# A change to a kernel

A Trainium2 kernel in raw Bass. Each change is traced through the code before it is run; then its result is given, and at the end why.

## The kernel

This version passes the check below. Parts that the changes do not touch are left out, as marked.

~~~python
from contextlib import ExitStack
import concourse.bass as bass
from concourse import mybir
ALU = mybir.AluOpType
ACT = mybir.ActivationFunctionType
AX = mybir.AxisListType.X
F32 = mybir.dt.float32
F32R = mybir.dt.float32r
BF16 = mybir.dt.bfloat16
U32 = mybir.dt.uint32
P = 128
HALF = 512
# ... lines 13 to 18 left out
def wait(eng, sem, value):
    if isinstance(value, int) and value <= 0:
        return
    eng.wait_ge(sem, value)
def flamingo_gated_layer(nc, x, ctx, mask, g_xattn, g_ffn, Wq, bq, Wk, bk, Wv, bv, W2, scale, scale1, out):
    B, C, T = x.shape
    S = ctx.shape[2]
    HEADS, D = 16, C // 16
    CB = C // P
    QH = P // D
    QUADS = C // P
    NQ = B * QUADS
    SJ = S // P
    TH = T // HALF
    TC = HALF // P
    KC = T // P
    INV_SQRT_D = 1.0 / float(D) ** 0.5
# ... lines 36 to 43 stand in the diff
    kx_scr = nc.dram_tensor("kx_scr", [2, B, QUADS, S], F32, kind="Internal").ap()
    tm_scr = nc.dram_tensor("tm_scr", [B, QUADS, T], F32, kind="Internal").ap()
    ctxs = ExitStack()
    with ctxs:
        def sem(name, stack=ctxs):
            return stack.enter_context(nc.semaphore(name))
        def sb(name, shape, dt, stack=ctxs):
            return stack.enter_context(nc.sbuf_tensor(name, shape, dt))
# ... lines 52 to 55 left out
        ones = sb("ones", [P, D], F32)
        neg_half = sb("neg_half", [P, CB], F32)
        w2q = sb("w2q", [P, KC, T], BF16)
# ... lines 59 to 63 left out
        def f8_step(step, y, big, q, isnan):
# ... lines 65 to 70 left out
            if step == 3:
                return nc.vector.tensor_tensor(q, y, big, ALU.subtract)
# ... lines 73 to 75 left out
        with ExitStack() as st:
            w_names = ("k", "v", "q")
            w_hi = {w: sb(f"w_hi_{w}", [P, CB, C], F32R, st) for w in w_names}
            w_lo = {w: sb(f"w_lo_{w}", [P, CB, C], F32R, st) for w in w_names}
            bias_q = sb("bias_q", [P, CB], F32, st)
            bias_k = sb("bias_k", [P, CB], F32, st)
            bias_v = sb("bias_v", [P, C], F32, st)
            sm_cols = sb("sm_cols", [P, B * SJ], F32, st)
            bank = [pb(f"bank{i}", [P, HALF], F32, st) for i in range(8)]
            with ExitStack() as su:
                w_nat = sb("w_nat", [P, 3, CB, C], F32, su)
                m_nat = sb("m_nat", [B * SJ, P], F32, su)
                m_rows = sb("m_rows", [B, T], F32, su)
                qx = sb("qx", [B, 2, T], F32R, su)
                kx = sb("kx", [B, 2, S], F32R, su)
# ... lines 91 to 99 left out
                hi_done = sem("hi_done", su)
                lo_done = sem("lo_done", su)
# ... lines 102 to 106 left out
                with nc.Block() as block:
                    @block.sync
                    def _(sp):
# ... lines 110 to 114 left out
                        for r in range(2):
                            for q in range(QUADS):
                                sp.dma_start(qx_scr[r, :, q, :], qx[:, r, :].bitcast(F32)).then_inc(stored, 16)
                                sp.dma_start(kx_scr[r, :, q, :], kx[:, r, :].bitcast(F32)).then_inc(stored, 16)
                        for q in range(QUADS):
                            sp.dma_start(tm_scr[:, q, :], m_rows[:, :]).then_inc(stored, 16)
                        wait(sp, stored, 16 * 5 * QUADS)
# ... lines 122 to 130 left out
                    def _(act):
                        act.dma_start(bias_k[:, :], bk.rearrange("(a p) -> p a", p=P), allow_slow_non_contiguous=True).then_inc(bias_loaded, 16)
                        act.dma_start(bias_q[:, :], bq.rearrange("(a p) -> p a", p=P), allow_slow_non_contiguous=True).then_inc(bias_loaded, 16)
                        act.dma_start(bias_v[:, :], bv.partition_broadcast(P)).then_inc(bias_loaded, 16)
                        for n, g in enumerate((g_xattn, g_ffn, scale, scale1)):
                            act.dma_start(gl[:, n:n + 1], g.partition_broadcast(P)).then_inc(gates_loaded, 16)
                        wait(act, gates_loaded, 64)
                        act.activation(gt[:, 0:2], gl[:, 0:2], ACT.Tanh).then_inc(tanh_done, 1)
                        for n, w in enumerate(w_names):
                            for cb in range(CB):
                                i = n * CB + cb
                                wait(act, w_turned, i + 1)
                                act.activation(w_hi[w][:, cb], bank[i % 6][:, :], ACT.Copy).then_inc(hi_done, 1)
                        wait(act, bias_loaded, 48)
                    @block.tensor
                    def _(pe):
                        wait(pe, ident_done, 2)
                        for n in range(3):
                            wait(pe, w_loaded[n], 16)
                            for cb in range(CB):
                                i = n * CB + cb
                                wait(pe, lo_done, i - 5)
# ... lines 153 to 157 left out
                        nc.tensor.transpose(bank[7][:, 0:B * SJ], m_nat[:, :], ident_f[0:B * SJ, 0:B * SJ]).then_inc(m_turned, 1)
                    @block.vector
                    def _(dve):
# ... lines 161 to 168 left out
                        for n, w in enumerate(w_names):
                            for cb in range(CB):
                                i = n * CB + cb
                                wait(dve, hi_done, i + 1)
                                nc.vector.tensor_tensor(w_lo[w][:, cb], bank[i % 6][:, :], w_hi[w][:, cb].bitcast(F32),
                                                        ALU.subtract).then_inc(lo_done, 1)
                        wait(dve, m_turned, 1)
                        chain(nc.vector.tensor_copy(sm_cols[:, :], bank[7][:, 0:B * SJ]))
                        chain(nc.vector.tensor_scalar(qx[:, 0, :], m_rows[:, :], -NEG_Q, None, ALU.mult))
                        nc.vector.tensor_scalar(qx[:, 1, :], m_rows[:, :], 1.0, NEG_Q, ALU.subtract, ALU.mult).then_inc(extra_done, 1)
                        nc.vector.tensor_scalar(kx[:, 0, :], m_rows[:, :], 1.0, -NEG_K, ALU.subtract, ALU.mult).then_inc(extra_done, 1)
# ... lines 180 to 187 left out
            with ExitStack() as pr:
                c_raw = sb("c_raw", [P, CB, S], F32, pr)
                x_raw = sb("x_raw", [P, CB, T], F32, pr)
                c_hi = sb("c_hi", [P, CB, S], F32R, pr)
                c_lo = sb("c_lo", [P, CB, S], F32R, pr)
                xn = x_raw
                x_hi = sb("x_hi", [P, CB, T], F32R, pr)
                x_lo = sb("x_lo", [P, CB, T], F32R, pr)
                m_b = sb("m_b", [P, T], F32, pr)
                m_bs = sb("m_bs", [P, T], F32, pr)
                stats = sb("stats", [P, CB, 2, 6], F32, pr)
                mv = sb("mv", [P, CB, 2], F32, pr)
                sm_now = sb("sm_now", [P, SJ], F32, pr)
                credit = sb("credit", [P, 1], F32, pr)
                W2B = KC // B
                w2f = sb("w2f", [P, W2B, T], F32, pr)
                w2big = sb("w2big", [P, T], F32, pr)
                w2nan = sb("w2nan", [P, T], BF16, pr)
                w2_loaded = sem("w2_loaded", pr)
                w2_chain = sem("w2_chain", pr)
                w2_done = sem("w2_done", pr)
                ve = sb("ve", [P, CB], F32, pr)
# ... lines 210 to 215 stand in the diff
                chi_done = sem("chi_done", pr)
                clo_done = sem("clo_done", pr)
                xhi_done = sem("xhi_done", pr)
                xlo_done = sem("xlo_done", pr)
                xn_done = sem("xn_done", pr)
                stats_done = sem("stats_done", pr)
                ve_done = sem("ve_done", pr)
                rstd_done = sem("rstd_done", pr)
                sm_set = sem("sm_set", pr)
                mbs_done = sem("mbs_done", pr)
# ... lines 226 to 232 stand in the diff
                G = 2 * GK + GV
                def run(eng, batch):
                    batch(0, True)
                    if B > 2:
                        with eng.Fori(1, B - 1) as b:
                            batch(b, True)
                    batch(B - 1, False)
                with nc.Block() as block:
                    @block.gpsimd
                    def _(pool):
# ... lines 243 to 248 stand in the diff
                        def batch(b, more):
# ... lines 250 to 269 stand in the diff
                            wait(act, clo_done, b * CB)
                            for cb in range(CB):
                                act.dma_start(c_raw[:, cb], ctx[b, cb * P:(cb + 1) * P, :]).then_inc(c_loaded[cb], 16)
                        def load_x(b):
                            wait(act, xlo_done, b * CB)
                            for cb in range(CB):
                                act.dma_start(x_raw[:, cb], x[b, cb * P:(cb + 1) * P, :]).then_inc(x_loaded[cb], 16)
                        def load_w2(b):
                            wait(act, w2_done, b)
                            act.dma_start(w2f[:, :, :], W2[bass.ds(b * (W2B * P), W2B * P), :].rearrange("(a p) n -> p a n", p=P)).then_inc(w2_loaded, 16)
                        def split_ctx(b):
                            wait(act, group_done, b * G - GK)
# ... lines 282 to 287 stand in the diff
                            wait(act, group_done, b * G)
# ... lines 289 to 294 stand in the diff
                                nc.scalar.activation(stage[:, g % STG], stage[:, g % STG], ACT.Copy,
                                                     scale=sm_now[:, j:j + 1]).then_inc(v_masked, 1)
                            if more:
# ... lines 298 to 303 stand in the diff
                        split_ctx(0)
                        run(act, batch)
                    @block.tensor
                    def _(pe):
                        def batch(b, more):
                            for g in range(G):
                                ready, hi, lo = (clo_done, c_hi, c_lo) if g < GK + GV else (xlo_done, x_hi, x_lo)
                                wait(pe, evacuated, b * G + g + 1 - NB)
                                acc = bank[g % NB][:, :]
                                for cb in range(CB):
                                    if g in (0, GK + GV):
                                        wait(pe, ready, b * CB + cb + 1)
                                    if GK <= g < GK + GV:
                                        j = g - GK
                                        s = slice(j * P, (j + 1) * P)
                                        pairs = ((hi[:, cb, s], w_hi["v"][:, cb]), (lo[:, cb, s], w_hi["v"][:, cb]),
                                                 (hi[:, cb, s], w_lo["v"][:, cb]))
                                    else:
                                        w, gg = ("k", g) if g < GK else ("q", g - GK - GV)
                                        o = slice((gg // 2) * P, (gg // 2 + 1) * P)
                                        s = slice((gg % 2) * HALF, (gg % 2 + 1) * HALF)
                                        pairs = ((w_hi[w][:, cb, o], hi[:, cb, s]), (w_lo[w][:, cb, o], hi[:, cb, s]),
                                                 (w_hi[w][:, cb, o], lo[:, cb, s]))
# ... lines 327 to 329 left out
                                last.then_inc(group_done, 1)
                        run(pe, batch)
                    @block.vector
                    def _(dve):
                        def low_ctx(b):
                            for cb in range(CB):
                                wait(dve, chi_done, b * CB + cb + 1)
                                nc.vector.tensor_tensor(c_lo[:, cb], c_raw[:, cb], c_hi[:, cb].bitcast(F32),
# ... lines 338 to 344 stand in the diff
                            else:
                                bias, m, gg = (bias_k, m_b, g) if g < GK else (bias_q, m_bs, g - GK - GV)
                                s = slice((gg % 2) * HALF, (gg % 2 + 1) * HALF)
                                nc.vector.scalar_tensor_tensor(to, acc, bias[:, gg // 2:gg // 2 + 1], m[:, s],
                                                               ALU.add, ALU.mult).then_inc(evacuated, 1)
                        def round_w2(b):
                            wait(dve, w2_loaded, 16 * (b + 1))
                            for a in range(W2B):
                                wf = w2f[:, a]
                                q = w2q[:, bass.ds(b * W2B + a, 1), :].rearrange("p a n -> p (a n)")
# ... lines 355 to 361 left out
                        def batch(b, more):
                            for cb in range(CB):
                                wait(dve, x_loaded[cb], 16 * (b + 1))
                                for h in range(2):
                                    nc.vector.bn_stats(stats[:, cb, h], x_raw[:, cb, h * HALF:(h + 1) * HALF]).then_inc(stats_done, 1)
                            wait(dve, v_masked, b * GV)
                            wait(dve, stats_done, 3 * CB * b + 2 * CB)
                            nc.vector.tensor_copy(sm_now[:, :], sm_cols[:, bass.ds(b * SJ, SJ)]).then_inc(sm_set, 1)
# ... lines 370 to 374 left out
                            for cb in range(CB):
                                nc.vector.tensor_scalar(xn[:, cb], x_raw[:, cb], mv[:, cb, 0:1], rstd[:, cb:cb + 1],
                                                        ALU.subtract, ALU.mult).then_inc(xn_done, 1)
                            wait(dve, m_loaded, 16 * (b + 1))
                            wait(dve, evacuated, b * G)
                            nc.vector.tensor_scalar(m_bs[:, :], m_b[:, :], INV_SQRT_D, None, ALU.mult).then_inc(mbs_done, 1)
                            for g in range(GK // 2):
                                evacuate(b, g)
                            for cb in range(CB):
                                wait(dve, xhi_done, b * CB + cb + 1)
                                nc.vector.tensor_tensor(x_lo[:, cb], xn[:, cb], x_hi[:, cb].bitcast(F32),
                                                        ALU.subtract).then_inc(xlo_done, 1)
                            for g in range(GK // 2, GK + GV // 2):
                                evacuate(b, g)
                            round_w2(b)
                            for g in range(GK + GV // 2, GK + GV):
# ... lines 391 to 394 left out
                            for g in range(GK + GV, G):
                                evacuate(b, g)
                        low_ctx(0)
                        run(dve, batch)
        with ExitStack() as at:
            NSLOT = 2 * SJ * QH
            KX, KS = 98, 100
            PR = 4
            XLEAD = 24
            k_st = [sb(f"k_st{i}", [P, QH, S], F32R, at) for i in range(2)]
            q_st = [sb(f"q_st{i}", [P, TH, QH, HALF], F32R, at) for i in range(2)]
# ... lines 406 to 417 stand in the diff
            max_rows = sb("max_rows", [2 * QH * TC, P], F32R, at)
            o_raw = sb("o_raw", [P, TH, HALF], F32, at)
            den = sb("den", [P, HALF], F32, at)
            den_c = sb("den_c", [P, HALF // 32], F32, at)
            inv_c = sb("inv_c", [P, HALF // 32], F32, at)
            tm_c = sb("tm_c", [P, TH, HALF // 32], F32, at)
            inv_b = sb("inv_b", [P, TH, HALF], F32, at)
            res = [sb(f"res{i}", [P, T], F32, at) for i in range(2)]
            y = sb("y", [P, T], F32, at)
            big = sb("big", [P, T], F32, at)
            y8 = sb("y8", [P, T], BF16, at)
            isnan = sb("isnan", [P, T], BF16, at)
# ... lines 430 to 432 left out
            ve2 = sb("ve2", [P, 1], F32, at)
            rs2 = sb("rs2", [P, 1], F32, at)
            rss = sb("rss", [P, 1], F32, at)
            s_bank = [pb(f"s_bank{i}", [P, HALF], F32, at) for i in range(2)]
            x_bank = [pb(f"x_bank{i}", [P, HALF], F32, at) for i in range(2)]
            o_bank = pb("o_bank", [P, HALF], F32, at)
            d_bank = pb("d_bank", [P, HALF], F32, at)
            m_bank = pb("m_bank", [P, HALF], F32, at)
# ... lines 441 to 449 stand in the diff
            max_done = sem("max_done", at)
            negmax_done = sem("negmax_done", at)
            max_turned = sem("max_turned", at)
            max_copied = sem("max_copied", at)
            max_set = sem("max_set", at)
            scores_ready = sem("scores_ready", at)
            exp_done = sem("exp_done", at)
            pair_done = sem("pair_done", at)
            pv_done = sem("pv_done", at)
            den_done = sem("den_done", at)
            o_copied = sem("o_copied", at)
            den_copied = sem("den_copied", at)
            den_moved = sem("den_moved", at)
            inv_done = sem("inv_done", at)
            inv_moved = sem("inv_moved", at)
            inv_spread = sem("inv_spread", at)
            tm_loaded = sem("tm_loaded", at)
            res_loaded = sem("res_loaded", at)
            norm_done = sem("norm_done", at)
            rs2_done = sem("rs2_done", at)
            y8_turned = sem("y8_turned", at)
            y8_copied = sem("y8_copied", at)
# ... lines 472 to 478 stand in the diff
            def maxima_at(n, k):
                return (n + 1, 1, k - XLEAD) if k >= XLEAD else (n, 0, k + NSLOT - XLEAD)
            def tile_of_max(i):
                return i // 32, i % 32 // 8, i % 8 // 2, i % 2
            def run(eng, period):
                for n in range(-2, 2):
                    period(n, n % 2)
                with eng.Fori(1, NQ // 2 - 1) as i:
                    period(2 * i, 0)
                    period(2 * i + 1, 1)
                for n in range(NQ - 2, NQ + 2):
                    period(n, n % 2)
            with nc.Block() as block:
                @block.tensor
                def _(pe):
# ... lines 494 to 500 stand in the diff
                    def scores_for_max(m, p, i):
                        th, h, tc, sh = tile_of_max(i)
                        if i == 0:
                            wait(pe, stacked, 16 * STACK_DMAS * (m + 1))
                        wait(pe, max_done, NSLOT * m + i - 1)
                        nc.tensor.matmul(x_bank[i % 2][:, :], q_st[p][0:KX, th, h, tc * P:(tc + 1) * P],
                                         k_st[p][0:KX, h, sh * HALF:(sh + 1) * HALF],
                                         start=True, stop=True).then_inc(x_ready, 1)
                    def times_v(m, p, c):
                        th, j = c // SJ, c % SJ
                        if c == 0:
                            wait(pe, v_loaded, 16 * (m + 1))
                        if j == 0:
                            wait(pe, o_copied, 2 * m + th)
                        wait(pe, exp_done, NSLOT * m + QH * (c + 1))
                        for h in range(QH):
                            last = nc.tensor.matmul(o_bank[D * h:D * (h + 1), :], v_t[p][:, j, D * h:D * (h + 1)],
                                                    probs[:, c % PR, h, :], start=(j == 0), stop=(j == SJ - 1))
                        last.then_inc(pv_done, 1)
                    def denominators(m, r):
                        th, i = r // 4, r % 4
                        if i == 0:
                            wait(pe, den_copied, 2 * m + th)
                        wait(pe, pair_done, SJ * m + r + 1)
                        for h in range(QH):
                            last = nc.tensor.matmul(d_bank[D * h:D * (h + 1), :], ones[:, :], pair_sum[:, r % 2, h, :],
# ... lines 527 to 540 left out
                    def ffn(m, half, kc):
# ... lines 542 to 544 left out
                        last = nc.tensor.matmul(f_bank[:, :], y8_t[:, kc, :], w2q[:, kc, half * HALF:(half + 1) * HALF],
# ... lines 546 to 548 left out
                    def period(n, p):
                        for k in range(NSLOT):
                            if real(n):
                                scores(n, p, k)
                            m, odd, i = maxima_at(n, k)
                            if real(m):
                                scores_for_max(m, (p + odd) % 2, i)
                            if k % 4 == 0:
                                if k >= 8 and real(n):
                                    times_v(n, p, (k - 8) // 4)
                                if k < 8 and real(n - 1):
                                    times_v(n - 1, 1 - p, 14 + k // 4)
                            if k % 8 == 2:
                                if k >= 18 and real(n):
                                    denominators(n, (k - 18) // 8)
                                if k < 18 and real(n - 1):
                                    denominators(n - 1, 6 + k // 8)
                            if k == 27 and real(n):
                                turn_max(n, 1)
                            if k == 59 and real(n + 1):
                                turn_max(n + 1, 0)
                            if k == 54 and real(n - 1):
                                turn_y8(n - 1)
                            if 2 <= k < 2 + KC and real(n - 2):
                                ffn(n - 2, 0, k - 2)
                            if 13 <= k < 13 + KC and real(n - 2):
# ... lines 575 to 577 left out
                def _(act):
                    def exp(n, k):
                        c, h = k // QH, k % QH
                        if h == 0:
                            wait(act, pv_done, 2 * SJ * n + c - PR + 1)
                            wait(act, pair_done, SJ * n + c // 2 - PR // 2 + 1)
                        wait(act, scores_ready, NSLOT * n + k + 1)
                        nc.scalar.activation(probs[:, c % PR, h, :], s_bank[k % 2][:, :], ACT.Exp).then_inc(exp_done, 1)
                    def copy_o(m, th):
                        wait(act, pv_done, 2 * SJ * m + SJ * (th + 1))
                        wait(act, norm_done, NORM_STEPS * (m - 1) + 1)
# ... lines 589 to 610 stand in the diff
                                exp(n, k)
                            if k == 5 and real(n - 1):
                                copy_o(n - 1, 1)
                            if k == 12 and real(n - 1):
                                copy_den(n - 1, 1)
                            if k == 28 and real(n):
                                copy_max(n, 1)
                            if k == 37 and real(n):
# ... lines 619 to 626 stand in the diff
                                copy_max(n + 1, 0)
                    run(act, period)
                @block.vector
                def _(dve):
                    def maximum(m, i):
                        th, h, tc, sh = tile_of_max(i)
                        if i % 32 == 0:
                            wait(dve, negmax_done, 3 * (2 * m + th - 1))
                        wait(dve, x_ready, NSLOT * m + i + 1)
                        at = h * TC + tc
                        nc.vector.tensor_reduce(part_max[:, th, sh, at:at + 1], x_bank[i % 2][:, :], AX,
                                                ALU.max).then_inc(max_done, 1)
                    def negate_max(m, th):
                        done = 3 * (2 * m + th)
                        wait(dve, max_done, NSLOT * m + 32 * (th + 1))
                        wait(dve, negmax_done, done)
                        nc.vector.tensor_tensor(row_max[:, :], part_max[:, th, 0], part_max[:, th, 1], ALU.max).then_inc(negmax_done, 1)
                        wait(dve, negmax_done, done + 1)
                        wait(dve, max_turned, 2 * m + th)
                        R = QH * TC
                        nc.vector.tensor_scalar(neg_max[:, 0:R], row_max[:, :], -1.0, None, ALU.mult).then_inc(negmax_done, 1)
                        wait(dve, negmax_done, done + 2)
                        nc.vector.scalar_tensor_tensor(neg_max[:, R:2 * R], row_max[:, :], -1.0, neg_max[:, 0:R].bitcast(F32),
# ... lines 650 to 660 stand in the diff
                        x1 = res[p]
                        if step != 4:
# ... lines 663 to 669 stand in the diff
                            wait(dve, res_loaded, 16 * (m + 1))
                            ins = nc.vector.tensor_tensor(x1[:, :], x1[:, :], y[:, :], ALU.add)
                        elif step in (2, 3):
                            ins = nc.vector.bn_stats(st2[:, step - 2], x1[:, (step - 2) * HALF:(step - 1) * HALF])
                        elif step == 4:
                            ins = nc.vector.bn_aggr(mv2[:, :], st2[:, :, :])
                        elif step == 5:
                            wait(dve, rs2_done, m)
                            ins = nc.vector.tensor_scalar(ve2[:, :], mv2[:, 1:2], EPS, None, ALU.add)
                        elif step == 6:
                            wait(dve, rs2_done, m + 1)
                            ins = nc.vector.tensor_tensor(rss[:, :], rs2[:, :], scl[:, :], ALU.mult)
                        elif step == 7:
                            ins = nc.vector.tensor_scalar(y[:, :], x1[:, :], mv2[:, 0:1], rss[:, 0:1], ALU.subtract, ALU.mult)
# ... lines 684 to 688 left out
                    def add_ffn(m, p, half):
                        s = slice(half * HALF, (half + 1) * HALF)
                        wait(dve, ffn_done, 2 * m + half + 1)
                        nc.vector.scalar_tensor_tensor(res[p][:, s], f_bank[:, :], g2[:, 0:1], res[p][:, s], ALU.mult,
# ... lines 693 to 695 left out
                    def period(n, p):
                        for k in range(NSLOT):
                            m, odd, i = maxima_at(n, k)
                            if NORM_AT.get(k) == 4 and real(n - 1):
                                wait(dve, norm_done, NORM_STEPS * (n - 1) + 4)
                            if real(m):
                                maximum(m, i)
                            if k == 11 and real(n - 2):
                                add_ffn(n - 2, p, 0)
                            if k == 16 and real(n - 1):
                                invert(n - 1, 1)
                            if k == 22 and real(n - 2):
                                add_ffn(n - 2, p, 1)
                            if k == 23 and real(n):
                                negate_max(n, 1)
                            if k == 48 and real(n):
                                invert(n, 0)
                            if k == 55 and real(n + 1):
                                negate_max(n + 1, 0)
                            if k in NORM_AT and real(n - 1):
                                norm(n - 1, 1 - p, NORM_AT[k])
                    run(dve, period)
                @block.gpsimd
                def _(pool):
                    def add_pair(n, r):
                        wait(pool, exp_done, NSLOT * n + 2 * QH * (r + 1))
# ... lines 722 to 731 stand in the diff
                                add_pair(n, r)
# ... lines 733 to 740 stand in the diff
                    nc.gpsimd.memset(neg_max[:, :].bitcast(F32), 0.0).then_inc(init_done, 1)
                    run(pool, period)
                @block.sync
                def _(sp):
                    qx_q = qx_scr.rearrange("r b q t -> r (b q) t")
                    kx_q = kx_scr.rearrange("r b q t -> r (b q) t")
                    tm_q = tm_scr.rearrange("b q t -> (b q) t")
# ... lines 748 to 792 stand in the diff
                    def store(m, p):
                        wait(sp, ffn_added, 2 * (m + 1))
                        sp.dma_start(out_rows[bass.ds(m * P, P), :], res[p][:, :]).then_inc(out_stored, 16)
                    def period(n, p):
# ... lines 797 to 804 stand in the diff
                        if real(n):
                            load_tm(n)
                        if real(n - 2):
                            store(n - 2, p)
                        if real(n):
                            set_max(n, 1, p)
                            load_res(n, p)
                            move_den(n, 0)
                            move_inv(n, 0)
                        if real(n + 1):
# ... lines 815 to 820 left out
def kernel(**inputs):
# ... lines 822 to 827 left out
    for name in _INS:
        a = _np.ascontiguousarray(inputs[name])
        arrays[f"in_{name}_dram"] = a
        args.append(nc.dram_tensor(f"in_{name}_dram", a.shape, _mybir.dt.from_np(a.dtype), kind="ExternalInput").ap())
    shape = arrays["in_x_dram"].shape
    args.append(nc.dram_tensor("out_0_dram", shape, _mybir.dt.float32, kind="ExternalOutput").ap())
# ... lines 834 to 836 left out
~~~

## The check

Each version is built for the chip and then run in the instruction-level simulator with its race detector on. The run must end, and the outputs must be finite and agree with the reference within bounds. A version can fail by a data race, a semaphore race, a deadlock, NaN or inf, wrong values, a read of memory that it has not written, or a refusal by the build. The simulator fills memory that was never written with NaN and refuses most reads of bytes that still belong to an earlier tile. The race detector takes semaphore waits and drains, with what follows from them, as order. Queue order serves between TensorE's matmuls and transposes, except in the row-tile case below; on another engine it does not order a compute instruction's write after an earlier compute instruction's read, whatever the distance. It also counts as data races, when nothing orders them, two engines on one PSUM bank and 32-partition quadrant, reads included; two matmuls from different row tiles of one tiling mode into one bank and quadrant; and two Pool instructions in which different Q7 cores both read or both write the same 16 partitions, the cores being counted from each operand's start partition. A wait on an engine's compute instruction covers its earlier compute instructions. Most reads of SBUF or PSUM bytes last written under another tensor's name are refused, padding included.

## Change 1, to the kernel above

~~~diff
--- before.py
+++ after.py
@@ -36,8 +36,8 @@
     assert (C, T, S, D, TH) == (512, 1024, 1024, 32, 2)
     x_rows = x.rearrange("b c t -> (b c) t")
     out_rows = out.rearrange("b c t -> (b c) t")
-    q_scr = nc.dram_tensor("q_scr", [B * C, T], F32, kind="Internal").ap()
-    k_scr = nc.dram_tensor("k_scr", [B * C, S], F32, kind="Internal").ap()
+    q_scr = nc.dram_tensor("q_scr", [2, B * C, T], F32, kind="Internal").ap()
+    k_scr = nc.dram_tensor("k_scr", [2, B * C, S], F32, kind="Internal").ap()
     v_scr = nc.dram_tensor("v_scr", [NQ, S, P], F32, kind="Internal").ap()
     inv_scr = nc.dram_tensor("inv_scr", [TH, QH, HALF], F32, kind="Internal").ap()
     qx_scr = nc.dram_tensor("qx_scr", [2, B, QUADS, T], F32, kind="Internal").ap()
@@ -210,6 +210,8 @@
                 rstd = sb("rstd", [P, CB], F32, pr)
                 STG = 4
                 stage = sb("stage", [P, STG, HALF], F32, pr)
+                stage_hi = sb("stage_hi", [P, 2, HALF], F32R, pr)
+                stage_lo = sb("stage_lo", [P, 2, HALF], F32R, pr)
                 c_loaded = [sem(f"c_loaded{i}", pr) for i in range(CB)]
                 x_loaded = [sem(f"x_loaded{i}", pr) for i in range(CB)]
                 m_loaded = sem("m_loaded", pr)
@@ -226,7 +228,10 @@
                 group_done = sem("group_done", pr)
                 evacuated = sem("evacuated", pr)
                 v_masked = sem("v_masked", pr)
-                stage_stored = [sem(f"stage_stored{i}", pr) for i in range(STG)]
+                v_stored = [sem(f"v_stored{i}", pr) for i in range(STG)]
+                qk_hi = sem("qk_hi", pr)
+                qk_lo = sem("qk_lo", pr)
+                qk_stored = [sem(f"qk_stored{i}", pr) for i in range(2)]
                 NB = len(bank)
                 GK = CB * 2
                 GV = SJ
@@ -243,6 +248,12 @@
                         def batch(b, more):
                             wait(pool, ve_done, b + 1)
                             nc.gpsimd.tensor_tensor(rstd[:, :], ve[:, :], neg_half[:, :], ALU.pow).then_inc(rstd_done, 1)
+                            for e in range(2 * GK):
+                                wait(pool, qk_hi, b * 2 * GK + e + 1)
+                                wait(pool, qk_stored[e % 2], 32 * (b * GK + e // 2))
+                                g = e if e < GK else e + GV
+                                nc.gpsimd.tensor_tensor(stage_lo[:, e % 2], stage[:, g % STG], stage_hi[:, e % 2].bitcast(F32),
+                                                        ALU.subtract).then_inc(qk_lo, 1)
                         run(pool, batch)
                     @block.sync
                     def _(sp):
@@ -250,20 +261,24 @@
                             wait(sp, evacuated, b * G)
                             sp.dma_start(m_b[:, :], mask[b, 0, :].partition_broadcast(P)).then_inc(m_loaded, 16)
                             for g in range(G):
-                                src = stage[:, g % STG]
                                 if GK <= g < GK + GV:
                                     j = g - GK
                                     wait(sp, v_masked, b * GV + j + 1)
                                     dst = v_scr[bass.ds(b * QUADS, QUADS), j * P:(j + 1) * P, :].rearrange("q s d -> s q d")
-                                    src = src.rearrange("p (q d) -> p q d", q=QUADS)
-                                else:
-                                    wait(sp, evacuated, b * G + g + 1)
-                                    to, gg = (k_scr, g) if g < GK else (q_scr, g - GK - GV)
-                                    dst = to[bass.ds(b * C + (gg // 2) * P, P), (gg % 2) * HALF:(gg % 2 + 1) * HALF]
-                                sp.dma_start(dst, src).then_inc(stage_stored[g % STG], 16)
+                                    src = stage[:, g % STG].rearrange("p (q d) -> p q d", q=QUADS)
+                                    sp.dma_start(dst, src).then_inc(v_stored[g % STG], 16)
+                                    continue
+                                to, gg, e = (k_scr, g, g) if g < GK else (q_scr, g - GK - GV, g - GV)
+                                s = slice((gg % 2) * HALF, (gg % 2 + 1) * HALF)
+                                wait(sp, qk_lo, b * 2 * GK + e + 1)
+                                for part, src in ((0, stage_hi), (1, stage_lo)):
+                                    sp.dma_start(to[part, bass.ds(b * C + (gg // 2) * P, P), s],
+                                                 src[:, e % 2].bitcast(F32)).then_inc(qk_stored[e % 2], 16)
                         run(sp, batch)
                         for i in range(STG):
-                            wait(sp, stage_stored[i], 16 * B * (G // STG))
+                            wait(sp, v_stored[i], 16 * B * (GV // STG))
+                        for i in range(2):
+                            wait(sp, qk_stored[i], 32 * B * GK)
                     @block.scalar
                     def _(act):
                         def load_ctx(b):
@@ -282,6 +297,11 @@
                             for cb in range(CB):
                                 wait(act, c_loaded[cb], 16 * (b + 1))
                                 nc.scalar.activation(c_hi[:, cb], c_raw[:, cb], ACT.Copy).then_inc(chi_done, 1)
+                        def high(b, g):
+                            e = g if g < GK else g - GV
+                            wait(act, evacuated, b * G + g + 1)
+                            wait(act, qk_stored[e % 2], 32 * (b * GK + e // 2))
+                            nc.scalar.activation(stage_hi[:, e % 2], stage[:, g % STG], ACT.Copy).then_inc(qk_hi, 1)
                         def batch(b, more):
                             if more:
                                 load_ctx(b + 1)
@@ -289,6 +309,8 @@
                             for cb in range(CB):
                                 wait(act, xn_done, b * CB + cb + 1)
                                 nc.scalar.activation(x_hi[:, cb], xn[:, cb], ACT.Copy).then_inc(xhi_done, 1)
+                            for g in range(GK):
+                                high(b, g)
                             for g in range(GK, GK + GV):
                                 j = g - GK
                                 wait(act, evacuated, b * G + g + 1)
@@ -298,6 +320,8 @@
                                 load_x(b + 1)
                                 load_w2(b + 1)
                                 split_ctx(b + 1)
+                            for g in range(GK + GV, G):
+                                high(b, g)
                         load_ctx(0)
                         load_x(0)
                         load_w2(0)
@@ -338,7 +362,10 @@
                                                         ALU.subtract).then_inc(clo_done, 1)
                         def evacuate(b, g):
                             wait(dve, group_done, b * G + g + 1)
-                            wait(dve, stage_stored[g % STG], 16 * (b * (G // STG) + g // STG))
+                            if GK <= g - STG < GK + GV:
+                                wait(dve, v_stored[g % STG], 16 * (b * (GV // STG) + (g - STG - GK) // STG + 1))
+                            else:
+                                wait(dve, qk_lo, b * 2 * GK + (g - STG if g < GK + STG else g - STG - GV) + 1)
                             acc, to = bank[g % NB][:, :], stage[:, g % STG]
                             if GK <= g < GK + GV:
                                 nc.vector.tensor_tensor(to, acc, bias_v[:, :], ALU.add).then_inc(evacuated, 1)
@@ -406,12 +433,6 @@
             probs = sb("probs", [P, PR, QH, HALF], F32, at)
             pair_sum = sb("pair_sum", [P, 2, QH, HALF], F32, at)
             v_t = [sb(f"v_t{i}", [P, SJ, P], F32, at) for i in range(2)]
-            k_raw = sb("k_raw", [P, S], F32, at)
-            q_raw = sb("q_raw", [P, T], F32, at)
-            k_hi = sb("k_hi", [P, S], F32R, at)
-            k_lo = sb("k_lo", [P, S], F32R, at)
-            q_hi = sb("q_hi", [P, T], F32R, at)
-            q_lo = sb("q_lo", [P, T], F32R, at)
             part_max = sb("part_max", [P, TH, 2, QH * TC], F32, at)
             row_max = sb("row_max", [P, QH * TC], F32, at)
             neg_max = sb("neg_max", [P, P], F32R, at)
@@ -441,9 +462,6 @@
             f_bank = pb("f_bank", [P, HALF], F32, at)
             f_bank_b = f_bank[:, :].bitcast(BF16)
             init_done = sem("init_done", at)
-            raw_loaded = sem("raw_loaded", at)
-            hi_done = sem("split_hi_done", at)
-            lo_done = sem("split_lo_done", at)
             stacked = sem("stacked", at)
             v_loaded = sem("v_loaded", at)
             x_ready = sem("x_ready", at)
@@ -472,7 +490,7 @@
             ffn_done = sem("ffn_done", at)
             ffn_added = sem("ffn_added", at)
             out_stored = sem("out_stored", at)
-            STACK_DMAS = 8 * QH
+            STACK_DMAS = 4 + 4 * TH
             NORM_STEPS = 14
             def real(n):
                 return not isinstance(n, int) or 0 <= n < NQ
@@ -494,7 +512,7 @@
                     def scores(n, p, k):
                         th, j, h = k // 32, k % 32 // QH, k % QH
                         if j == 0 and h == 0:
-                            wait(pe, max_set, 32 * (2 * n + th + 1))
+                            wait(pe, max_set, 16 * (2 * n + th + 1))
                         wait(pe, exp_done, NSLOT * n + k - 1)
                         nc.tensor.matmul(s_bank[k % 2][:, :], k_st[p][0:KS, h, j * P:(j + 1) * P],
                                          q_st[p][0:KS, th, h, :], start=True, stop=True).then_inc(scores_ready, 1)
@@ -589,22 +607,16 @@
                         nc.scalar.activation(o_raw[:, th], o_bank[:, :], ACT.Copy).then_inc(o_copied, 1)
                     def copy_den(m, th):
                         wait(act, den_done, SJ * m + 4 * (th + 1))
-                        wait(act, den_moved, 16 * QH * (2 * m + th))
+                        wait(act, den_moved, 16 * (2 * m + th))
                         nc.scalar.activation(den[:, :], d_bank[:, :], ACT.Copy).then_inc(den_copied, 1)
                     def copy_max(m, th):
                         wait(act, max_turned, 2 * m + th + 1)
-                        wait(act, max_set, 32 * (2 * m + th))
+                        wait(act, max_set, 16 * (2 * m + th))
                         nc.scalar.activation(max_rows[:, :], m_bank[0:2 * QH * TC, 0:P], ACT.Copy).then_inc(max_copied, 1)
                     def copy_y8(m):
                         wait(act, y8_turned, m + 1)
                         wait(act, ffn_done, 2 * m)
                         nc.scalar.activation(y8_t[:, :, :].rearrange("p k m -> p (k m)"), f_bank_b, ACT.Copy).then_inc(y8_copied, 1)
-                    def split_hi(m, what):
-                        if what == 0:
-                            wait(act, raw_loaded, 32 * (m + 1))
-                            wait(act, stacked, 16 * STACK_DMAS * m)
-                        hi, raw = ((k_hi, k_raw), (q_hi, q_raw))[what]
-                        nc.scalar.activation(hi[:, :], raw[:, :], ACT.Copy).then_inc(hi_done, 1)
                     def period(n, p):
                         for k in range(NSLOT):
                             if real(n):
@@ -619,8 +631,6 @@
                                 copy_o(n, 0)
                             if k == 44 and real(n):
                                 copy_den(n, 0)
-                            if k in (47, 50) and real(n + 2):
-                                split_hi(n + 2, (k - 47) // 3)
                             if k == 55 and real(n - 1):
                                 copy_y8(n - 1)
                             if k == 60 and real(n + 1):
@@ -650,11 +660,11 @@
                                                        ALU.mult, ALU.subtract).then_inc(negmax_done, 1)
                     def invert(m, th):
                         done = 2 * (2 * m + th)
-                        wait(dve, den_moved, 16 * QH * (2 * m + th + 1))
+                        wait(dve, den_moved, 16 * (2 * m + th + 1))
                         wait(dve, inv_moved, 16 * (2 * m + th))
                         nc.vector.reciprocal(inv_c[:, :], den_c[:, :]).then_inc(inv_done, 1)
                         wait(dve, inv_done, done + 1)
-                        wait(dve, tm_loaded, 16 * QH * (m + 1))
+                        wait(dve, tm_loaded, 16 * TH * (m + 1))
                         nc.vector.scalar_tensor_tensor(inv_c[:, :], inv_c[:, :], g1[:, 0:1], tm_c[:, th], ALU.mult,
                                                        ALU.mult).then_inc(inv_done, 1)
                     def norm(m, p, step):
@@ -663,7 +673,7 @@
                             wait(dve, norm_done, NORM_STEPS * m + step)
                         if step == 0:
                             wait(dve, o_copied, 2 * (m + 1))
-                            wait(dve, inv_spread, 16 * QH * 2 * (m + 1))
+                            wait(dve, inv_spread, 16 * 2 * (m + 1))
                             ins = nc.vector.tensor_tensor(y[:, :], o_raw[:, :, :].rearrange("p a t -> p (a t)"),
                                                           inv_b[:, :, :].rearrange("p a t -> p (a t)"), ALU.mult)
                         elif step == 1:
@@ -722,10 +732,6 @@
                         wait(pool, den_done, SJ * n + r - 1)
                         a = 2 * r % PR
                         nc.gpsimd.tensor_tensor(pair_sum[:, r % 2], probs[:, a], probs[:, a + 1], ALU.add).then_inc(pair_done, 1)
-                    def split_lo(m, what):
-                        wait(pool, hi_done, 2 * m + what + 1)
-                        hi, lo, raw = ((k_hi, k_lo, k_raw), (q_hi, q_lo, q_raw))[what]
-                        nc.gpsimd.tensor_tensor(lo[:, :], raw[:, :], hi[:, :].bitcast(F32), ALU.subtract).then_inc(lo_done, 1)
                     def period(n, p):
                         for r in range(SJ):
                             if real(n):
@@ -733,8 +739,6 @@
                             if r == 3 and real(n - 1):
                                 wait(pool, norm_done, NORM_STEPS * (n - 1) + 6)
                                 nc.gpsimd.tensor_tensor(rs2[:, :], ve2[:, :], neg_half[:, 0:1], ALU.pow).then_inc(rs2_done, 1)
-                            if r in (5, 6) and real(n + 2):
-                                split_lo(n + 2, r - 5)
                     for i in range(2):
                         nc.gpsimd.memset(k_st[i][96:P, :, :].bitcast(F32), 1.0).then_inc(init_done, 1)
                         wait(pool, init_done, i + 1)
@@ -748,45 +752,38 @@
                     def stack(m, p):
                         wait(sp, scores_ready, NSLOT * (m - 1))
                         wait(sp, x_ready, NSLOT * (m - 1))
-                        wait(sp, lo_done, 2 * (m + 1))
-                        wait(sp, hi_done, 2 * (m + 1))
-                        for h in range(QH):
-                            rows = slice(D * h, D * (h + 1))
-                            for at, part in ((0, k_hi), (32, k_hi), (64, k_lo)):
-                                sp.dma_start(k_st[p][at:at + D, h, :].bitcast(F32), part[rows, :].bitcast(F32)).then_inc(stacked, 16)
-                            sp.dma_start(k_st[p][96:98, h, :].bitcast(F32), kx_q[:, bass.ds(m, 1), :].rearrange("r o t -> r (o t)")).then_inc(stacked, 16)
-                            for at, part in ((0, q_hi), (32, q_lo), (64, q_hi)):
-                                sp.dma_start(q_st[p][at:at + D, :, h, :].bitcast(F32), part[rows, :].bitcast(F32).rearrange("d (a t) -> d a t", a=TH)).then_inc(stacked, 16)
-                            sp.dma_start(q_st[p][96:98, :, h, :].bitcast(F32), qx_q[:, bass.ds(m, 1), :].rearrange("r o (a t) -> r (o a) t", a=TH)).then_inc(stacked, 16)
+                        rows = bass.ds(m * P, P)
+                        k_part = [k_scr[part, rows, :].rearrange("(h d) s -> d h s", d=D) for part in range(2)]
+                        q_part = [q_scr[part, rows, :].rearrange("(h d) (a t) -> d a h t", d=D, a=TH) for part in range(2)]
+                        for at, part in ((0, 0), (D, 1), (2 * D, 0)):
+                            sp.dma_start(k_st[p][at:at + D, :, :].bitcast(F32), k_part[part]).then_inc(stacked, 16)
+                        sp.dma_start(k_st[p][96:98, :, :].bitcast(F32), kx_q[:, bass.ds(m, 1), :].broadcast_to((2, QH, S))).then_inc(stacked, 16)
+                        for at, part in ((0, 0), (D, 0), (2 * D, 1)):
+                            for th in range(TH):
+                                sp.dma_start(q_st[p][at:at + D, th, :, :].bitcast(F32), q_part[part][:, th]).then_inc(stacked, 16)
+                        for th in range(TH):
+                            row = qx_q[:, bass.ds(m, 1), th * HALF:(th + 1) * HALF]
+                            sp.dma_start(q_st[p][96:98, th, :, :].bitcast(F32), row.broadcast_to((2, QH, HALF))).then_inc(stacked, 16)
                     def load_v(m, p):
                         wait(sp, pv_done, 2 * SJ * (m - 1))
                         sp.dma_start(v_t[p][:, :, :], v_scr[bass.ds(m, 1), :, :].rearrange("o (j s) d -> s (o j) d", s=P)).then_inc(v_loaded, 16)
-                    def load_raw(m):
-                        wait(sp, lo_done, 2 * m)
-                        wait(sp, hi_done, 2 * m)
-                        sp.dma_start(k_raw[:, :], k_scr[bass.ds(m * P, P), :]).then_inc(raw_loaded, 16)
-                        sp.dma_start(q_raw[:, :], q_scr[bass.ds(m * P, P), :]).then_inc(raw_loaded, 16)
                     def move_den(m, th):
                         wait(sp, den_copied, 2 * m + th + 1)
-                        for h in range(QH):
-                            sp.dma_start(den_c[D * h:D * (h + 1), :], den[D * h:D * h + 1, :]).then_inc(den_moved, 16)
+                        sp.dma_start(den_c[:, :], den[0:P:D, :]).then_inc(den_moved, 16)
                     def move_inv(m, th):
                         wait(sp, inv_done, 2 * (2 * m + th + 1))
                         sp.dma_start(inv_scr[th].rearrange("h (u v) -> (h u) v", u=D), inv_c[:, :]).then_inc(inv_moved, 16)
                         wait(sp, inv_moved, 16 * (2 * m + th + 1))
                         wait(sp, norm_done, NORM_STEPS * (m - 1) + 1)
-                        for h in range(QH):
-                            sp.dma_start(inv_b[D * h:D * (h + 1), th, :], inv_scr[th, h, :].partition_broadcast(D)).then_inc(inv_spread, 16)
+                        sp.dma_start(inv_b[:, th, :], inv_scr[th].unsqueeze(1).broadcast_to((QH, D, HALF))).then_inc(inv_spread, 16)
                     def load_tm(m):
-                        wait(sp, inv_spread, 16 * QH * 2 * m)
-                        for h in range(QH):
-                            sp.dma_start(tm_c[D * h:D * (h + 1), :, :], tm_q[bass.ds(m, 1), :].rearrange("o (a u v) -> u (o a) v", a=TH, u=D)).then_inc(tm_loaded, 16)
+                        wait(sp, inv_spread, 16 * 2 * m)
+                        for th in range(TH):
+                            row = tm_q[bass.ds(m, 1), th * HALF:(th + 1) * HALF]
+                            sp.dma_start(tm_c[:, th, :], row.broadcast_to((QH, HALF))).then_inc(tm_loaded, 16)
                     def set_max(m, th, p):
                         wait(sp, max_copied, 2 * m + th + 1)
-                        R = QH * TC
-                        for r in range(2):
-                            sp.dma_start(q_st[p][KX + r:KX + r + 1, th, :, :].bitcast(F32),
-                                         max_rows[r * R:(r + 1) * R, :].bitcast(F32)).then_inc(max_set, 16)
+                        sp.dma_start(q_st[p][KX:KS, th, :, :].bitcast(F32), max_rows[:, :].bitcast(F32)).then_inc(max_set, 16)
                     def load_res(m, p):
                         wait(sp, out_stored, 16 * (m - 1))
                         sp.dma_start(res[p][:, :], x_rows[bass.ds(m * P, P), :]).then_inc(res_loaded, 16)
@@ -797,8 +794,6 @@
                         if real(n + 1):
                             stack(n + 1, 1 - p)
                             load_v(n + 1, 1 - p)
-                        if real(n + 2):
-                            load_raw(n + 2)
                         if real(n - 1):
                             move_den(n - 1, 1)
                             move_inv(n - 1, 1)
~~~

### Trace

1. Hunks in order.
- `q_scr`, `k_scr` gain a leading dimension of 2.
- `stage_hi`, `stage_lo` are added: `[P, 2, HALF]` F32R, 4096 B per partition each.
- `stage_stored` becomes `v_stored[4]`, `qk_hi`, `qk_lo`, `qk_stored[2]`.
- Pool gains 16 subtracts per batch.
- SP stores V from `stage`, and Q/K from `stage_hi`/`stage_lo`. The final waits change.
- ACT gains `high(b, g)`, 8 calls before V and 8 after `split_ctx(b + 1)`.
- DVE `evacuate` gets new slot waits.
- The attention block drops six [P,1024] tensors, `raw_loaded`, both split semaphores, `split_hi`, `split_lo` and `load_raw`.
- `STACK_DMAS` becomes 12. The units of `max_set`, `den_moved`, `inv_spread` and `tm_loaded` change.
- `stack`, `move_den`, `move_inv`, `load_tm` and `set_max` use fewer, larger DMAs.

2. Constants: CB=4, GK=8, GV=8, G=24, STG=4, NB=8, QH=4, D=32, TH=2. Is each `e` consistent? K uses e=g, 0..7. Q uses e=g-8, so g=16..23 gives 8..15. Pool's `g = e + GV` gives 16 for e=8. The three engines agree.

3. Is a `stage` slot overwritten too early?
- b=0, g=4: `qk_lo >= 1`, so group 0 has been subtracted.
- g=8: `qk_lo >= 5`, group 4.
- g=12: the previous user is V group 8, and `v_stored[0] >= 16`.
- g=16: `v_stored[0] >= 32`, group 12.
- g=20: 20-4-8+1 = 9, e=8, group 16.
- b=1, g=0: 16-4+1 = 13, e=12, group 20 of batch 0, slot 0.
- Last batch, g=23: b*16+12, e=11, group 19.
Pool's subtract follows `qk_hi`, so `qk_lo` also covers ACT's read of `stage`. Every slot closes.

4. Are `stage_hi` and `stage_lo` overwritten while being stored? For e=2, ACT and Pool wait `qk_stored[0] >= 32`, the two full DMAs of e=0. For e=15 in batch b the value is 32*(8b+7), seven earlier pairs of that parity in the batch. Those stores waited on `qk_lo`, which also closes Pool's read of `stage_hi`. Two DMAs share one semaphore, but the wait takes their whole sum, and the next pair starts only after `qk_lo`, which needs that sum. The Trainium skill's DMA page warns about partial sums of in-flight DMAs; here no later pair can fill in. Final totals: 32*B*8 per parity, and 16*B*2 per `v_stored`. Both agree.

5. Can the new order block?
- DVE evacuates 0..3, then needs `xhi_done`. ACT makes `x_hi` before any `high`, so `x_lo` follows.
- DVE g=4 needs e=0. ACT `high(0)` needs of its own batch only evacuation 0, and Pool has already made `rstd`.
- ACT V masks wait for evacuations 8..15, and each slot wait is fed by SP or Pool. `round_w2(b)` precedes evacuations 12..15, so `load_w2(b+1)` finds `w2_done` at b+1.
- ACT `split_ctx(b+1)` waits for 24(b+1)-8 groups, that is through V. PE's last V group g=15 needs evacuation through group 7, available before any Q `high`.
- DVE g=20 needs `high(16)`, which follows `split_ctx`. The lines between V and Q evacuation on DVE are left out; a wait there for `chi_done` would be fed by ACT before `high(16)`.
- Pool finishes e=15 before the next `rstd`, and every input of e=15 belongs to the finished batch.
No cycle.

6. Space in the projection phase. `w2q` 16384, `w_hi`/`w_lo` 49152, `bias_v` 2048, six large tensors 98304, `m_b`/`m_bs` 8192, `w2big`+`w2nan` 6144, `stage` 8192, new 8192. Sum 196608, plus `w2f` at 4096*(8/B), plus small items. With B=4 that is 204800 plus small items, against about 212992. With B=2 it would be 212992 before the small items and would not fit. B is not printed. The `Fori(1, B - 1)` path and the `bass.ds` indices on `b` have use only above 2, so B=4 or 8 is the likelier reading; a residual risk stays. Attention loses 24576 bytes.

7. Are the split products kept? K rows are now hi, lo, hi and Q rows hi, hi, lo. The products are hi·hi, lo·hi, hi·lo, the same three. `k_part` is (32,4,1024), as is `k_st[p][at:at+D]`. `q_part[part][:, th]` is (32,4,512), matching `q_st[p][at:at+D, th]`. `kx` broadcasts (2,1,S) to (2,4,S). DMAs: 3+1+3*2+2 = 12 = 4+4*TH.

8. Are the larger DMAs mapped properly?
- `den[0:P:D, :]` is 4 rows of 512. Flat index 512h+16u+v lands in `den_c[32h+u, v]`. The partition step sits in dim 0, which the Trainium skill's DMA rules ask for.
- `inv_scr[th]` as (4,32,512) goes to partition 32h+d.
- `tm_c`: a row repeated four times gives `[32h+u, v]`. A source may repeat.
- `set_max`: row 16r+4h+tc, column c goes to `q_st[98+r, th, h, 128tc+c]`, as before.
Counts: `max_set` 16 per (m,th); `den_moved` 16; `inv_spread` 32 per m; `tm_loaded` 32 per m. All waits printed match.

9. Waits that went with removed blocks: `lo_done` and `hi_done` in `stack`. They held the data order, now given by the drained stores at the end of the projection block. They also did something else: `split_lo(0)` ran on Pool after the memsets, so `lo_done >= 2` put `memset(k_st[i][96:P])` and `memset(neg_max)` before SP's first `stack(0)`. What orders them now? At m=0 the waits `NSLOT * (m - 1)` are negative and skipped. The DMA into `k_st[0][96:98]` and the memset would then need an `init_done` wait on SP. The place for one, between SP's `period` and `run(sp, period)`, lies in the lines left out (815 to 820). The printed `neg_max` memset raises `init_done` to 3, while the printed Pool waits use only 1 and 2. A wait for 3 on SP would cover both memsets, and through `stacked`, `x_ready` and `max_done` DVE's `neg_max` writes too. The deciding line is left out; this stays open, a real B risk.

10. Reuse of `k_st`/`q_st`: `stack(m)` waits scores and x matmuls of m-2, 64*(m-1) each, unchanged. Rows 98 and 99 of `q_st` are not touched by `stack`, and the memset ones in `k_st` stay. `tm_c` waits `inv_spread` 32m, after both uses for m-1.

11. Weighing. Slot counts, store counts, engine order, shapes and mappings all close. The riskiest new access is `stack(0)` writing `k_st[0][96:98]` beside Pool's memset. No printed line closes it, but the third `init_done` increment points to an unprinted waiter. The space total at B=2 comes second. Nothing printed proves a fault, so the forecast is a pass with clear doubt, a data race being the main alternative.

Verdict before the run: it passes the check (chance of passing: 60 in 100).

### Result

The version failed with a semaphore race.

~~~text
SemaphoreRace: PE (I-2980) waits for semaphore $150 v_loaded >= 16, which can be met by SP (I-9198) (incremented it to 16) and also by SP (I-9213) (incremented it to 32): on hardware the wait may pass after either.
~~~

## Trying a fix

PE's wait is `times_v(0, ...)` at c=0: `v_loaded >= 16`, meant for `load_v(0)` (SP I-9198, to 16). SP issues `load_v(1)` (I-9213, to 32) early in period 0, before PE's wait at k=8 can order it. Its guard, `2 * SJ * (m - 1)`, is 0 at m=1, so nothing orders the second increment after the first. Formerly `stack(1)` waited for `lo_done` and `hi_done` at 4, fed by `load_raw(1)`, which SP issued behind `load_v(0)`; its `raw_loaded` increments likely supplied the order. The change removed that chain. A repair can put increment 32 after the wait or after increment 16. A PE-side order would delay the prefetch, so `load_v` waits for its earlier loads. The reshaped `max_set`, `den_moved`, `inv_spread` and `tm_loaded` are closed by their consumers' waits.

~~~diff
--- before.py
+++ after.py
@@ -767,4 +767,5 @@
                     def load_v(m, p):
                         wait(sp, pv_done, 2 * SJ * (m - 1))
+                        wait(sp, v_loaded, 16 * m)
                         sp.dma_start(v_t[p][:, :, :], v_scr[bass.ds(m, 1), :, :].rearrange("o (j s) d -> s (o j) d", s=P)).then_inc(v_loaded, 16)
                     def move_den(m, th):
~~~

Before each V load SP now sees the sum of all earlier ones, so increment 32 follows increment 16, and likewise for every later m. The awaited DMA is already issued and depends on nothing later, so no cycle arises; at m=0 the wait is skipped. Counts and space stay as they are. The main doubt is a second fault in later periods, such as another order that the removed raw loads supplied, for instance around `res_loaded`. Chance of passing: 77 in 100.

The patched version passed the check.

The pass confirms that ordering each V load behind the earlier ones removes the race and that the check finds no second fault behind it; the patched version was not run on a chip. The patch cures the fault and keeps the change whole. It gives up the overlap of `load_v(1)` with `load_v(0)`, and SP's later DMAs queue behind that wait. The doubt about `res_loaded` was not borne out.

## Why change 1 failed

The rule comes from the semaphore check: an increment that a wait for at least a count did not count, but by which the wait can also be met in place of a counted one, must be ordered after the wait or after the increments counted. Before the change, the waits of `stack(1)` most likely gave the second order, through the full count of `raw_loaded`, whose DMAs SP had issued after `load_v(0)`.

A chip is exposed too. The Trainium skill's DMA page says that the engines of a DMA finish independently, so two DMAs in flight on one semaphore can fill 16 before the first has landed. PE could then multiply by stale data in `v_t[0]`.

The trace in hindsight. Step 9 went wrong. It took up the removed `lo_done` and `hi_done` waits, said "They held the data order, now given by the drained stores", and looked further only at the memsets. It did not ask what those waits did for `load_v`, the next call after `stack`. Step 4 had the rule that decides the case, but applied it only to `qk_stored`; step 10 checked reuse of `k_st` and `q_st`, not `v_t`. Writing out SP's order for n=-1 and n=0, with the `pv_done` guard at 0 for m=1, would have shown two V loads with no printed wait between them that covers the first.

Step 6's B=2 space doubt is not a fault: the failing version was built and ran. Step 9's memset doubt is not the fault reported; the patch does not touch that place, and the patched version passed. Step 11 therefore ranked the wrong access as riskiest. Its "Nothing printed proves a fault" was also false, since `load_v`, its guard, SP's calls around it and PE's wait are all printed.

To carry over. When a change removes a load, split or other stage together with its waits, list every later DMA on that queue that the waits held back, and recheck each semaphore shared by successive DMAs, above all in the first trips where the remaining guards are zero.
